# A change to a kernel

A Trainium2 kernel in raw Bass. Each change is traced through the code before it is run; then its result is given, and at the end why.

## The inputs

From the reference program:

~~~python
kernel_name = 'mk_seq_preln_d2_jaxref_r8_0fda52'
~~~

The reference program's inputs, by name, type and shape:

~~~text
L0_attn_x: float32 [2, 1024, 128]
L0_attn_norm_attn_w: float32 [128]
L0_attn_Wq: float32 [128, 128]
L0_attn_Wk: float32 [128, 32]
L0_attn_Wv: float32 [128, 32]
L0_attn_Wo: float32 [128, 128]
L0_attn_qn_w: float32 [8]
L0_attn_kn_w: float32 [8]
L0_attn_ssm_norm_w: float32 [128]
L0_attn_Wx: float32 [128, 320]
L0_attn_Wdt: float32 [64, 128]
L0_attn_bdt: float32 [128]
L0_attn_A_log: float32 [128, 128]
L0_attn_Dp: float32 [128]
L0_attn_Wsel: float32 [128, 128]
L0_attn_bsel: float32 [128]
L0_attn_sel_gate: float32 [128]
L0_attn_Wimp: float32 [128, 128]
L0_attn_bimp: float32 [128]
L0_attn_Wg: float32 [128, 128]
L0_attn_bg: float32 [128]
L0_attn_Wout: float32 [128, 128]
L0_attn_norm_ffn_w: float32 [128]
L0_attn_W1: float32 [128, 1024]
L0_attn_W2: float32 [512, 128]
L0_ffn_scores: float32 [512, 8]
L0_ffn_expert_weights: float32 [512, 2]
L0_ffn_expert_indices: int32 [512, 2]
L0_ffn_w1: float32 [8, 128, 512]
L0_ffn_w2: float32 [8, 512, 128]
L0_ffn_bias: float32 [128]
L1_attn_W_dq: float32 [32, 128]
L1_attn_W_uq: float32 [128, 32]
L1_attn_W_dkv: float32 [32, 128]
L1_attn_W_uk: float32 [128, 32]
L1_attn_W_uv: float32 [128, 32]
L1_attn_W_o: float32 [128, 128]
L1_ffn_w_r1: float32 [128, 32]
L1_ffn_b_r1: float32 [32]
L1_ffn_w_r2: float32 [32, 8]
L1_ffn_b_r2: float32 [8]
L1_ffn_w_h1: float32 [128, 32]
L1_ffn_b_h1: float32 [32]
L1_ffn_w_h2: float32 [32, 1]
L1_ffn_b_h2: float32 [1]
L1_ffn_expert_w1: float32 [8, 256, 64]
L1_ffn_expert_b1: float32 [8, 64]
L1_ffn_expert_w2: float32 [8, 64, 384]
L1_ffn_expert_b2: float32 [8, 384]
L1_ffn_w_s1: float32 [256, 64]
L1_ffn_b_s1: float32 [64]
L1_ffn_w_s2: float32 [64, 384]
L1_ffn_b_s2: float32 [384]
L1_ffn_shared_weight: float32 []
L1_ffn_w_f1: float32 [128, 256]
L1_ffn_b_f1: float32 [256]
L1_ffn_w_f2: float32 [256, 128]
L1_ffn_b_f2: float32 [128]
L1_ffn_integration_weight: float32 [128]
L1_ffn_mu: float32 [128]
~~~

## The kernel

This version passes the check below. Parts that the changes do not touch are left out, as marked.

~~~python
import numpy as np
import concourse.bass as bass
from concourse import mybir
from contextlib import ExitStack, contextmanager
F32 = mybir.dt.float32
BF16 = mybir.dt.bfloat16
I32 = mybir.dt.int32
ALU = mybir.AluOpType
ACT = mybir.ActivationFunctionType
AX = mybir.AxisListType
D = 128
BATCH, SEQ = 2, 1024
T = BATCH * SEQ
BLK = 512
NBLK = T // BLK
TILE = 128
NT = T // TILE
HEADS, KV, HD = 16, 4, 8
GROUPS = 4
N_STATE = 128
R_DT = 64
FF0 = 512
EXPERTS = 8
MOE_T = 512
EH = 64
BIG = 1.0e30
COLS = ["norm_attn_w", "ssm_norm_w", "bdt", "Dp", "bsel", "sel_gate", "bimp", "bg", "norm_ffn_w", "qn", "kn",
# ... lines 28 to 30 left out
MATS = {"ident": 128, "center": 128, "rot": 128, "mean128": 1, "stat_c": 32, "stat_q": 32, "stat_k": 32,
# ... lines 32 to 42 left out
class Core:
    def __init__(self, nc, ctx):
        self.nc, self.ctx = nc, ctx
        self.sem_ctx, self.sems, self.stale = ctx, [], []
        pairs = [ctx.enter_context(nc.psum_tensor(f"banks{2 * i}_{2 * i + 1}", [128, 2, BLK], F32)) for i in range(4)]
        self.pair = [p[:, :, :] for p in pairs]
# ... lines 49 to 51 left out
        self.cols = self.sb("cols", [128, len(COLS)])
        self.x = self.sb("x", [128, T])
        self.hn = self.sb("hn", [128, T])
    def sb(self, name, shape, dt=F32, ctx=None):
        return (ctx or self.ctx).enter_context(self.nc.sbuf_tensor(name, shape, dt))
    def sem(self, name):
        s = self.sem_ctx.enter_context(self.nc.semaphore(name))
        self.sems.append(s)
        return s
# ... lines 61 to 63 left out
        ctx = ExitStack()
# ... lines 65 to 73 left out
        for ctx, _ in self.stale:
# ... lines 75 to 80 left out
    def m(self, name, rows=128, lo=0, n=None):
        o = MOFF[name] + lo
        return self.mats[0:rows, o:o + (MATS[name] - lo if n is None else n)]
    def m_at(self, name, rows, cols=None):
        o = MOFF[name]
        cols = cols or slice(0, MATS[name])
# ... lines 87 to 92 left out
def linker(eng, sem):
    n = [0]
    def link(ins):
        n[0] += 1
        ins.then_inc(sem, 1)
# ... lines 98 to 101 left out
def sl(i, w=BLK):
    return slice(i * w, (i + 1) * w)
Q_ORDER = [0, 0, 0, 1, 1, 1, 2, 2, 2]
K_ORDER = [0, 1, 2] * 3
def attention(k, tag, q_lin, k_lin, k_heads, v, causal, attn_t, front, units, tok=None, residual=False,
# ... lines 107 to 113 left out
    KROWS = MROW + 3
    QT = SEQ // TILE
    UNITS = 2 * GROUPS
    CONSTS = 3 if causal else 1
    RING = 3
    with ExitStack() as ctx:
# ... lines 120 to 160 left out
        for place in range(2 * NE):
# ... lines 162 to 180 left out
        mparts_ready = [k.sem(f"{tag}_mparts_ready{h}") for h in range(2)]
# ... lines 182 to 189 left out
        normed = k.sem(f"{tag}_normed")
        own_dve = k.sem(f"{tag}_own_dve")
        own_norm = k.sem(f"{tag}_own_norm")
        final_turned = k.sem(f"{tag}_final_turned")
        final_copied = k.sem(f"{tag}_final_copied")
        vst = [k.sb(f"{tag}_vst{i}", [128, QT, nk, 32], F32, ctx) for i in range(2)]
        vst_cleared = k.sem(f"{tag}_vst_cleared")
# ... lines 197 to 202 stand in the diff
            eng.dma_start(ka[i % RING][HD * j:HD * j + HD, :, :], k_lin[K_ORDER[j], :, heads, sl(b, SEQ)])\
                .then_inc(loaded[i % 2], 16)
        with nc.Block() as block:
            @block.sync
            def _(sp):
                def load_part(i, p):
                    g, b = units[i]
                    if i == first_of[b]:
                        sp.wait_ge(front.sent[b][p], 32)
# ... lines 212 to 218 left out
                    for j in range(9):
                        if K_ORDER[j] == p:
                            load_k(sp, i, j)
                        if Q_ORDER[j] == p:
                            sp.dma_start(qa[i % RING][HD * j:HD * j + HD, :, :],
                                         q_lin[Q_ORDER[j], :, 4 * g:4 * g + 4, sl(b, SEQ)]).then_inc(loaded[i % 2], 16)
# ... lines 225 to 232 left out
                def mirror(i):
# ... lines 234 to 237 left out
                    sp.dma_start(ku[i % 2][64:128, :, :], ka[i % RING][0:64, :, BLK:SEQ]).then_inc(mirrored[i % 2], 16)
# ... lines 239 to 260 left out
            def _(pool):
# ... lines 262 to 264 left out
                nc.gpsimd.tensor_copy(ident_b[:, :], k.m("ident")).then_inc(const_ready, 1)
# ... lines 266 to 277 left out
            def _(pe):
                def kj(j):
                    return 0 if shared else j
                def max_unit(i, n):
# ... lines 282 to 286 left out
                    for lo in range(0, w, BLK):
# ... lines 288 to 293 left out
                        ins = nc.tensor.matmul(out[:, lo:hi], lhs, rhs, start=True, stop=not diag)
                        if diag:
                            ins = nc.tensor.matmul(out[:, w - TILE:w], ident_b[:, :], mask_qk[:, :], start=False,
                                                   stop=True)
                    ins.then_inc(max_scored, 1)
                def turn_max(i, half):
                    pe.wait_ge(mparts_ready[half], i + 1)
                    if i > 0:
                        pe.wait_ge(normed, 2 * i - 1 + half)
# ... lines 303 to 307 left out
                def exp_unit(i, s):
# ... lines 309 to 315 left out
                    for jj in range(2):
# ... lines 317 to 321 left out
                        ins = nc.tensor.matmul(out[:, c0:BLK], ka[i % RING][0:KROWS, kj(j), sl(kt, TILE)],
                                               qa[i % RING][0:KROWS, j, qb * BLK + c0:(qb + 1) * BLK], start=True,
                                               stop=not diag)
                        if diag:
                            ins = nc.tensor.matmul(out[:, c0:c0 + TILE], ident_b[:, :], mask_kq[:, :],
                                                   start=False, stop=True)
                        ins.then_inc(exp_scored, 1)
                def pv_quad(i, kt_slot, vstage, part):
# ... lines 330 to 337 left out
                    cols = slice(c0, mid) if part == 0 else slice(mid, BLK)
# ... lines 339 to 345 left out
                def turn_out(i, qb):
                    pe.wait_ge(osb_ready, 2 * i + qb + 1)
                    pe.wait_ge(normed, 2 * i + qb)
# ... lines 349 to 353 left out
                        last = nc.tensor.matmul(turned[:, sl(t, TILE)], osb[:, sl(t, TILE)], k.m("ident"),
                                                start=True, stop=True)
# ... lines 356 to 396 left out
                pe.wait_ge(normed, 16)
# ... lines 398 to 405 left out
            def _(act):
                def rows(i, half):
# ... lines 408 to 410 left out
                    nc.scalar.copy(mrow[:, half, :], turned[0:12, :]).then_inc(mrow_ready[half], 1)
                def out_copy(i, qb):
                    act.wait_ge(pv_done, NE * i + half_end[qb] + 1)
                    act.wait_ge(oturned, 2 * i + qb)
                    nc.scalar.copy(osb[:, :], out_acc[:, :]).then_inc(osb_ready, 1)
# ... lines 416 to 434 left out
                def stage(i):
# ... lines 436 to 440 left out
                    if i == first_of[b]:
                        front.v_wait(act, b)
                    heads = slice(g, g + 1) if shared else slice(4 * g, 4 * g + 4)
                    nc.scalar.copy(vst[i % 2][:, :, :, 0:HD], v[:, b * QT:(b + 1) * QT, heads, :]).then_inc(vstaged, 1)
# ... lines 445 to 452 left out
                for n in range(NBLK if not residual else 0):
                    act.wait_ge(final_turned, n + 1)
                    nc.scalar.copy(attn_t[:, sl(n)], k.bank[n % 2][:, :]).then_inc(final_copied, 1)
            @block.vector
            def _(dve):
                def link(ins, value, sem=own_dve):
                    ins.then_inc(sem, 1)
# ... lines 460 to 465 left out
                def combine(i, half):
# ... lines 467 to 476 left out
                    nc.vector.tensor_tensor(mp[:, :, 2, :], mr, mp[:, :, 1, :], ALU.subtract)\
                        .then_inc(mparts_ready[half], 1)
                    dve.wait_ge(mparts_ready[half], i + 1)
                def out_norm(i, qb):
                    dve.wait_ge(oturned, 2 * i + qb + 1)
                    dve.wait_ge(normed, 2 * i + qb)
# ... lines 483 to 486 left out
                    dst = attn_tok[:, t0:t0 + 4, sl(g, 32)].rearrange("p t (j c) -> p t j c", j=4)
                    nc.vector.tensor_tensor(dst, tv[:, :, :, 0:8],
                                            rden[:, :, :].unsqueeze(3).to_broadcast([128, 4, 4, 8]), ALU.mult)\
                        .then_inc(normed, 1)
# ... lines 491 to 516 left out
class HybridFront:
    Q_BANK = [0, 2, 1, 3]
    ROT_BANK = [1, 3, 6, 0]
    def __init__(self, k, d, ctx, scan, rall, sqc, v, attn_t):
        self.k, self.d = k, d
        self.scan, self.rall, self.sqc, self.v = scan, rall, sqc, v
# ... lines 523 to 527 left out
        self.wr = k.sb("wr", [128, 160], ctx=ctx)
        self.tq = scan.bt[:, :].rearrange("p (c t) -> p c t", c=2)
        self.tk = k.sb("rope_k", [128, 2, BLK], ctx=ctx)
        self.sqq = [scan.ct[:, sl(i)] for i in range(2)]
# ... lines 532 to 539 stand in the diff
        self.k_main, self.k_rest = (k.sb(f"front_work{i}", [128, BLK], ctx=ctx)[:, :] for i in range(2))
        self.tables_in = k.sem("front_tables_in")
        self.scaled = k.sem("front_scaled")
        self.fold_made = k.sem("front_fold_made")
# ... lines 544 to 571 left out
        self.kept = scan.kept
        self.scan_in = k.sem("front_scan_in")
        self.part_ready = [[k.sem(f"front_part_ready{h}{p}") for p in range(3)] for h in range(2)]
        self.sent = [[k.sem(f"front_sent{h}{p}") for p in range(3)] for h in range(2)]
    def send(self, sp, h, p):
        sp.wait_ge(self.part_ready[h][p], 2)
        sp.dma_start(self.d["q_lin"][p][:, sl(h, SEQ)], self.qparts[p][:, sl(h, SEQ)]).then_inc(self.sent[h][p], 16)
        sp.wait_ge(self.part_ready[h][p], 3)
        lin = self.d["k_lin"][p, 0:32, sl(h, SEQ)].rearrange("c (n t) -> n c t", n=2)
        sp.dma_start(lin, self.kparts[p][sl(h, 64), :]).then_inc(self.sent[h][p], 16)
# ... lines 582 to 589 left out
        load_part(0, 2)
    def sync_second(self, sp):
        for p in range(3):
            self.send(sp, 1, p)
# ... lines 594 to 605 stand in the diff
        nc, scan = self.k.nc, self.scan
        pool.wait_ge(self.part_ready[0][2], 3)
        pool.wait_ge(self.part_ready[1][2], 3)
        n = 0
# ... lines 610 to 615 stand in the diff
                        pool.wait_ge(kept, 16 * (n // 2))
                    x = scan.x_turned[:, 8 * b:8 * b + 8, channel:channel + 1].to_broadcast([128, 8, TILE])
                    nc.gpsimd.tensor_tensor(stage[:, :, :], scan.b_turned[:, 8 * b:8 * b + 8, :], x, ALU.mult)\
                        .then_inc(self.made_ahead, 1)
                    pool.wait_ge(self.made_ahead, n + 1)
                    pool.dma_start(self.d["ahead"][n], stage[:, :, :]).then_inc(kept, 16)
                    n += 1
        for i in range(2):
            pool.wait_ge(self.kept[i], 16 * (n // 2))
# ... lines 625 to 739 left out
    def scalar_first(self, act):
# ... lines 741 to 757 left out
        def highs(h):
            for i, b in enumerate((2 * h, 2 * h + 1)):
                act.wait_ge(self.unit_ready, 3 * h + i + 1)
                nc.scalar.copy(self.qparts[0][:, sl(b)], self.q_main[b]).then_inc(self.part_ready[h][0], 1)
            act.wait_ge(self.unit_ready, 3 * h + 3)
            rows = sl(h, 64)
            nc.scalar.copy(self.kparts[0][rows, :], self.k_main[rows, :]).then_inc(self.part_ready[h][0], 1)
        def middles(h, rest):
            for i, b in enumerate((2 * h, 2 * h + 1)):
                act.wait_ge(rest, i + 1)
                nc.scalar.copy(self.qparts[1][:, sl(b)], self.q_rest[b]).then_inc(self.part_ready[h][1], 1)
            act.wait_ge(rest, 3)
            rows = sl(h, 64)
            nc.scalar.copy(self.kparts[1][rows, :], self.k_rest[rows, :]).then_inc(self.part_ready[h][1], 1)
# ... lines 772 to 774 left out
        nc.scalar.copy(self.wkt[:, :], bank[4][0:32, 320:448]).then_inc(self.kturn_copied, 1)
# ... lines 776 to 781 left out
    def scalar_second(self, act):
# ... lines 783 to 785 left out
        nc.scalar.copy(self.rs_tok[:, :], k.bank[5][:, 0:NT]).then_inc(self.rs_copied, 1)
# ... lines 787 to 877 left out
    def vector_second(self, dve, n):
        k, nc = self.k, self.k.nc
        if n == 10:
            dve.wait_ge(self.v_made, 1)
            dve.wait_ge(self.rs_copied, 1)
            for j in range(4):
                nc.vector.tensor_tensor(self.v[:, :, :, :].rearrange("p (b j) g d -> p j b g d", j=4)[:, j],
                                        k.bank[6].rearrange("p (b j g d) -> p j b g d", b=NBLK, j=4, g=KV)[:, j],
                                        self.rs_tok[:, sl(j, 4)].unsqueeze(2).unsqueeze(3)
                                        .to_broadcast([128, NBLK, KV, HD]), ALU.mult)\
                .then_inc(self.v_taken, 1)
def by_head(lin):
    return lin.rearrange("p (h d) t -> p d h t", d=HD)
# ... lines 891 to 904 stand in the diff
        front = HybridFront(k, d, ctx, scan, rall, sqc, v, attn_t)
        attention(k, "attn0", by_head(d["q_lin"]), by_head(d["k_lin"][:, 0:32]), KV, v, False, attn_t, front,
                  [(g, b) for g in range(GROUPS) for b in range(2)], ssm_in, probs=sqc)
def prepare_scan(k, d, x_in, consts_in, rest_in, scan, hc, rall, sqc):
    with ExitStack() as ctx:
        prepare(k, d, ctx, x_in, consts_in, rest_in, scan, hc, rall, sqc)
# ... lines 911 to 917 stand in the diff
    sqc_ready = k.sem("prep_sqc")
    hc_ready = k.sem("prep_hc")
    stats_made = k.sem("prep_stats")
# ... lines 921 to 923 left out
    xn = k.sb("xn", [128, T], ctx=ctx)
    xg = k.sb("xg", [128, T], ctx=ctx)
    imp = k.sb("imp", [128, T], ctx=ctx)
    gate = k.sb("gate", [128, T], ctx=ctx)
# ... lines 928 to 934 stand in the diff
    bias_ready = k.sem("prep_bias")
    ones_set = k.sem("prep_ones")
    xn_ready = k.sem("prep_xn")
# ... lines 938 to 943 left out
    gate_ready = k.sem("prep_gate")
    bt_ready = k.sem("prep_bt")
    ct_ready = k.sem("prep_ct")
# ... lines 947 to 956 stand in the diff
    tables = k.sem("prep_tables")
    sent = k.sem("prep_sent")
    own_act = k.sem("prep_own_act")
    NB = NBLK
    order = [(what, b) for what in ("dr", "z", "sel") for b in range(NB)]
    for pair in ((0, 1), (2, 3)):
        order += [(what, b) for b in pair for what in ("B", "C")]
        order += [(what, b) for b in pair for what in ("imp", "g")]
        if pair[0] == 0:
            order += [("r1", b) for b in range(NB)]
    order += [("bturn", b) for b in range(NB)] + [("xturn", b) for b in range(NB)]
    place = {what: n for n, what in enumerate(order)}
# ... lines 969 to 972 left out
    with nc.Block() as block:
        @block.tensor
        def _(pe):
            def product(what, b):
# ... lines 977 to 981 left out
                if what == "dr":
                    pe.wait_ge(xn_ready, NB if b == 0 else b + 1)
                    ins = nc.tensor.matmul(out[0:R_DT, :], k.m("Wx", lo=0, n=R_DT), x, start=True, stop=True)
                elif what == "z":
                    pe.wait_ge(dr_ready, b + 1)
                    pe.wait_ge(ones_set, 1)
                    ins = nc.tensor.matmul(out[:, :], k.m("Wdt", R_DT + 1), dr[:, sl(b)], start=True, stop=True)
                elif what == "sel":
                    ins = nc.tensor.matmul(out[:, :], k.m("Wsel"), x, start=True, stop=True)
                elif what == "B":
                    ins = nc.tensor.matmul(out[:, :], k.m("Wx", lo=R_DT, n=N_STATE), x, start=True, stop=True)
                elif what == "C":
                    ins = nc.tensor.matmul(out[:, :], k.m("Wx", lo=R_DT + N_STATE, n=N_STATE), x, start=True, stop=True)
                elif what == "imp":
                    pe.wait_ge(xg_ready, b + 1)
                    ins = nc.tensor.matmul(out[:, :], k.m("Wimp"), xg[:, sl(b)], start=True, stop=True)
                elif what == "g":
                    ins = nc.tensor.matmul(out[:, :], k.m("Wg"), xg[:, sl(b)], start=True, stop=True)
                elif what == "r1":
                    rows = sl(b, 32)
                    ins = nc.tensor.matmul(out[:, :], k.m_at("spread_1", rows).to_broadcast([32, 128]), rall[rows, :],
                                           start=True, stop=True)
                else:
                    src = bt if what == "bturn" else gate
                    if what == "bturn":
                        pe.wait_ge(bt_ready, b + 1)
                    else:
                        pe.wait_ge(dtx_ready, b + 1)
                    for j in range(4):
                        ins = nc.tensor.transpose(out[:, sl(j, TILE)], src[:, sl(4 * b + j, TILE)], k.m("ident"))
                ins.then_inc(made, 1)
# ... lines 1013 to 1031 left out
        def _(act):
            link = linker(act, own_act)
            def ready(what, b):
                act.wait_ge(made, place[(what, b)] + 1)
                return bank_of(what, b)
# ... lines 1037 to 1044 left out
            nc.scalar.activation(a_neg, a_neg, ACT.Exp).then_inc(a_made, 1)
            for b in range(NB):
                out = ready("dr", b)
                nc.scalar.copy(dr[0:R_DT, sl(b)], out[0:R_DT, :]).then_inc(dr_ready, 1)
            for b in range(NB):
                out = ready("z", b)
                link(nc.scalar.activation(log1[:, sl(b)], out[:, :], ACT.Abs))
                link(nc.scalar.activation(log1[:, sl(b)], log1[:, sl(b)], ACT.Exp, scale=-1.0))
                nc.scalar.activation(log1[:, sl(b)], log1[:, sl(b)], ACT.Ln, bias=1.0).then_inc(logs_ready, 1)
            act.wait_ge(bias_ready, 1)
            for b in range(NB):
                out = ready("sel", b)
                nc.scalar.activation(xg[:, sl(b)], out[:, :], ACT.Sigmoid, bias=bsg[:, :], scale=k.c("sel_gate"))\
                    .then_inc(sel_ready, 1)
            for b in range(NB):
                out = ready("imp", b)
# ... lines 1061 to 1081 stand in the diff
                dve.wait_ge(made, place[(what, b)] + 1)
                return bank_of(what, b)
            link = linker(dve, own_dve)
            dve.wait_ge(consts_in, 32)
            nc.vector.tensor_tensor(bsg[:, :], k.c("bsel"), k.c("sel_gate"), ALU.mult).then_inc(bias_ready, 1)
            for b in range(NB):
                dve.wait_ge(sqc_ready, b + 1)
                nc.vector.tensor_copy(hc[:, sl(b)], k.bank[b][:, :]).then_inc(hc_ready, 1)
# ... lines 1090 to 1094 left out
            for b in range(NB):
                dve.wait_ge(spread, b + 1)
                dve.wait_ge(hc_ready, b + 1)
# ... lines 1098 to 1107 left out
            def gated(b):
                dve.wait_ge(imp_ready, b + 1)
                out = ready("B", b)
                nc.vector.tensor_tensor(bt[:, sl(b)], imp[:, sl(b)], out[:, :], ALU.mult).then_inc(bt_ready, 1)
                out = ready("C", b)
                nc.vector.tensor_tensor(ct[:, sl(b)], imp[:, sl(b)], out[:, :], ALU.mult).then_inc(ct_ready, 1)
            def input_of(b):
                dve.wait_ge(xs_ready, b + 1)
# ... lines 1116 to 1131 stand in the diff
                out = ready("r1", b)
                nc.vector.tensor_tensor(k.hn[:, sl(b)], hc[:, sl(b)], out[:, :], ALU.mult).then_inc(hn_ready, 1)
            input_of(0)
            input_of(1)
            gated(2)
# ... lines 1137 to 1146 stand in the diff
            pool.wait_ge(ones_set, 1)
            pool.wait_ge(consts_in, 32)
# ... lines 1149 to 1156 stand in the diff
                nc.gpsimd.tensor_tensor(gate[:, sl(b)], gate[:, sl(b)], xg[:, sl(b)], ALU.mult).then_inc(xs_ready, 1)
        @block.sync
        def _(sp):
# ... lines 1160 to 1186 stand in the diff
    dt = [k.sb(f"dt{i}", [128, SEQ], ctx=ctx) for i in range(4)]
    da = [k.sb(f"da{i}", [128, SEQ], ctx=ctx) for i in range(4)]
# ... lines 1189 to 1195 stand in the diff
    zeroed = k.sem("scan_zeroed")
# ... lines 1197 to 1209 stand in the diff
    y_taken = k.sem("scan_y_taken")
    AHEAD = 2
    UNITS = 16
    STEPS = D // UNITS
    y_bank = k.bank[0:2]
    def step_of(b, jj):
# ... lines 1216 to 1223 stand in the diff
    with nc.Block() as block:
        @block.sync
        def _(sp):
            def load(b, jj, n):
                row = dt_rows[bass.ds(32 * (n % 4) + 4 * jj + n // 4, 1), b * SEQ:(b + 1) * SEQ]
                u = UNITS * step_of(b, jj) + n
# ... lines 1230 to 1238 stand in the diff
                for n in range(UNITS):
                    load(b, 0, n)
                with sp.Fori(1, STEPS) as jj:
                    for n in range(UNITS):
                        load(b, jj, n)
        @block.tensor
        def _(pe):
            def fill(b, jj, n):
                s = step_of(b, jj)
                u = UNITS * s + n
                pair = k.pair[PAIR[n]]
                after(pe, state_ready, u + LAST_USE[n] + 1, u, -LAST_USE[n])
                if n in TURNED:
                    t = turned_index(b, jj, n)
                    buf = ut[TURNED.index(n) % 2]
                    for i in range(8):
                        pe.wait_ge(ut_ready, 8 * t + i + 1)
                        ins = nc.tensor.transpose(pair[:, i // 4, sl(i % 4, TILE)], buf[:, i, :], k.m("ident"))
# ... lines 1257 to 1279 stand in the diff
                                            skip_group_check=True)
                if h == 1:
                    last.then_inc(summed, 1)
            def open_sums():
                for h in range(2):
                    nc.tensor.matmul(y_bank[h][:, :], zero[:, :], zero[:, 0:1].to_broadcast([128, BLK]), start=True,
                                     stop=False, skip_group_check=True)
            def close_sums():
                for h in range(2):
                    last = nc.tensor.matmul(y_bank[h][:, :], zero[:, :], zero[:, 0:1].to_broadcast([128, BLK]),
                                            start=False, stop=True, skip_group_check=True)
                last.then_inc(y_done, 1)
            def step(b, jj, last):
                first = isinstance(jj, int) and jj == 0
                for n in range(UNITS):
                    if n % 2 == 1:
                        jp, h = n // 4 - 1, (n % 4) // 2
# ... lines 1297 to 1326 left out
        def _(act):
            nc.scalar.activation(k.warm[:, :], k.m("ident")[0:1, 0:1], ACT.Exp)
            def columns(b, jj):
# ... lines 1330 to 1333 left out
                nc.scalar.copy(a_now[:, :, :], src).then_inc(now_copied, 1)
                src = x_turned[:, 8 * b:8 * b + 8, :].rearrange("p t (g j) -> p t g j", g=4)
                nc.scalar.copy(x_now[:, :, :, :], src[:, :, :, bass.ds(4 * jj, 4)]).then_inc(now_copied, 1)
                act.wait_ge(now_copied, 2 * s + 2)
            def decay(b, jj, n):
                jp, g = n // 4, n % 4
# ... lines 1340 to 1342 left out
                act.wait_ge(dt_arrived[n % 4], 16 * (4 * s + jp + 1))
                nc.scalar.activation(da[n % 4][:, :], dt[n % 4][:, :], ACT.Exp, scale=a_now[:, g, jp:jp + 1])\
                    .then_inc(decay_ready, 1)
            def make_input(b, jj, n):
                jp, g = n // 4, n % 4
                t = turned_index(b, jj, n)
                after(act, ut_turned, t - 1, t, 2)
                for i in range(8):
                    nc.scalar.activation(ut[TURNED.index(n) % 2][:, i, :], b_turned[:, 8 * b + i, :], ACT.Copy,
                                         scale=x_now[:, i, g, jp:jp + 1]).then_inc(ut_ready, 1)
# ... lines 1353 to 1363 left out
        def _(dve):
            nc.vector.memset(zero[:, :], 0.0).then_inc(zeroed, 1)
            def unit(b, jj, n):
# ... lines 1367 to 1387 stand in the diff
                    cols = slice(b * SEQ + h * BLK, b * SEQ + (h + 1) * BLK)
                    last = nc.vector.scalar_tensor_tensor(ssm_in[:, cols], k.hn[:, cols], k.c("Dp"), y_bank[h][:, :],
                                                          ALU.mult, ALU.add)
                last.then_inc(y_taken, 1)
            for b in range(2):
                for n in range(UNITS):
# ... lines 1394 to 1401 left out
        def _(pool):
# ... lines 1403 to 1407 left out
            def unit(b, jj, n):
                s = step_of(b, jj)
                u = UNITS * s + n
                jp = n // 4
                if n % 4 == 0:
# ... lines 1413 to 1418 stand in the diff
            for b in range(2):
                for n in range(UNITS):
                    unit(b, 0, n)
                with pool.Fori(1, STEPS) as jj:
                    for n in range(UNITS):
                        unit(b, jj, n)
class MiddleFront:
# ... lines 1426 to 1429 left out
    def __init__(self, k, d, ctx, attn_t, ssm_in, v):
# ... lines 1431 to 1485 left out
        self.rest_ready = k.sem("mid_rest")
# ... lines 1487 to 1491 left out
        self.sent = [[k.sem(f"mid_sent{h}{p}") for p in range(3)] for h in range(2)]
# ... lines 1493 to 1499 left out
        self.rest = p[4:8]
# ... lines 1501 to 1510 left out
    def send(self, sp, h, p):
        sp.wait_ge(self.part_ready[h][p], 4)
        for which, lin in enumerate((self.d["q_lin"], self.d["k_lin"])):
            sp.dma_start(lin[p][:, sl(h, SEQ)], self.halves[h][which][p]).then_inc(self.sent[h][p], 16)
# ... lines 1515 to 1549 left out
    def before_ring(self, sp, slot):
        for p in range(3 if slot else 0):
            sp.wait_ge(self.sent[2 - slot][p], 32)
# ... lines 1553 to 1845 left out
    def vector_first(self, dve):
# ... lines 1847 to 1865 left out
        def token_weights():
# ... lines 1867 to 1877 left out
            wp, rest = self.wp, self.wrest
# ... lines 1879 to 1891 left out
        def add(i):
# ... lines 1893 to 1895 left out
            if b:
                ins = nc.vector.scalar_tensor_tensor(k.x[:, sl(b)], k.x[:, sl(b)], k.c("moe_bias"), bank[4 + i % 2][:, :],
                                                     ALU.add, ALU.add)
            else:
                ins = nc.vector.tensor_tensor(k.x[:, sl(b)], k.x[:, sl(b)], bank[4 + i % 2][:, :], ALU.add)
# ... lines 1901 to 1911 left out
        def normed(i, n, out, slot, sem):
# ... lines 1913 to 1915 left out
        self.keep, self.group_newton, self.normed = keep, group_newton, normed
# ... lines 1917 to 1990 left out
def latent_layer(k, d, attn_t, ssm_in):
    with ExitStack() as ctx:
        v = k.sb("v1", [128, NT, HEADS, HD], ctx=ctx)
        front = MiddleFront(k, d, ctx, attn_t, ssm_in, v)
# ... lines 1995 to 1997 left out
PICK_ROWS = 3 * EXPERTS + 3
# ... lines 1999 to 2001 left out
def refine(k, d, ctx, y):
# ... lines 2003 to 2022 left out
    sel = k.sb("route_sel", [PICK_ROWS, EXPERTS, EH], BF16, ctx)
# ... lines 2024 to 2034 left out
    gate = [k.retired(3 * BLK * i, 3 * BLK).rearrange("p (s f) -> p s f", f=BLK) for i in range(2)]
# ... lines 2036 to 2046 left out
    made = k.sem("control_made")
# ... lines 2048 to 2075 left out
    normed = k.sem("route_normed")
# ... lines 2077 to 2088 left out
    tables = k.sem("route_tables")
# ... lines 2090 to 2095 left out
    RING = WIDE + 2
# ... lines 2097 to 2109 left out
    def cols(u):
# ... lines 2111 to 2114 left out
    place = {g: n for n, g in enumerate(listed)}
# ... lines 2116 to 2128 left out
    with nc.Block() as block:
        @block.tensor
        def _(pe):
# ... lines 2132 to 2188 left out
            def ring(first, count):
                for n in range(first, first + count):
# ... lines 2191 to 2196 left out
                    ins = turn(out, b, r) if r < 2 else widen(out, b, r - 2)
                    ins.then_inc(ring_made, 1)
            def hidden(u, lo=0, hi=PAIRS + 1):
# ... lines 2200 to 2205 left out
                for p in range(lo, hi):
# ... lines 2207 to 2214 left out
                    ins = nc.tensor.matmul(out, lx, xi[:, cols(u)], start=True, stop=not second(u))
                    if second(u):
                        ins = nc.tensor.matmul(out, lv, v[:, cols(u)], start=False, stop=True)
# ... lines 2218 to 2433 left out
        def _(dve):
# ... lines 2435 to 2448 left out
            def choose():
                b_r2 = k.m("b_r2").unsqueeze(1).to_broadcast([128, 4, EXPERTS])
                for b in range(NBLK):
                    dve.wait_ge(logits_made, b + 1)
                    ins = nc.vector.tensor_tensor(lg[:, sl(b, 4), :], b_r2,
# ... lines 2454 to 2506 left out
            def read_beta(u):
# ... lines 2508 to 2516 left out
                nc.vector.tensor_scalar_sub(err[u % 2][:, :], xi[:, cols(u)], k.c("mu")).then_inc(err_ready, 1)
# ... lines 2518 to 2624 left out
        def _(pool):
            k.clear_stale(pool)
            def link(ins, value):
                ins.then_inc(tables, 1)
                pool.wait_ge(tables, value)
            link(nc.gpsimd.tensor_copy(ident_b[:, :], k.m("ident")), 1)
# ... lines 2631 to 2645 left out
            nc.gpsimd.tensor_tensor(b2w[:, :], b2_acc, b2, ALU.add).then_inc(tables, 1)
# ... lines 2647 to 2655 left out
def build_program(nc, d, y):
    with ExitStack() as ctx:
        k = Core(nc, ctx)
        scratch = {}
        for name, rows in (("q", HEADS), ("k", HEADS)):
            scratch[f"{name}_lin"] = nc.dram_tensor(f"{name}_lin", [3, rows * HD, T], BF16, kind="Internal").ap()
        scratch["dt_rows"] = nc.dram_tensor("dt_rows", [128, T], F32, kind="Internal").ap()
        d = {**d, **scratch}
# ... lines 2664 to 2672 stand in the diff
        ahead_kept = [k.sem(f"ahead_kept{i}") for i in range(2)]
        first = MOFF["eye96"]
        with nc.Block() as block:
            @block.scalar
            def _(act):
                act.dma_start(k.mats[:, 0:first], d["mats"][:, 0:first]).then_inc(consts_in, 16)
                act.dma_start(k.cols[:, :], d["cols"]).then_inc(consts_in, 16)
            @block.sync
            def _(sp):
                for h in range(2):
                    sp.dma_start(k.x[:, sl(h, SEQ)], d["x"][:, sl(h, SEQ)]).then_inc(x_in[h], 16)
                sp.dma_start(k.mats[:, first:], d["mats"][:, first:]).then_inc(rest_in, 16)
        with ExitStack() as layer:
            attn_t = k.sb("attn_t", [128, T], ctx=layer)
            ssm_in = k.sb("ssm_in", [128, T], ctx=layer)
            with ExitStack() as kept:
# ... lines 2689 to 2694 stand in the diff
                    with k.scope():
                        hybrid_attention(k, d, scan, rall, sqc, ssm_in, attn_t)
                with k.scope():
                    scan_whole(k, d, scan, ssm_in)
# ... lines 2699 to 2707 left out
def constants():
    i = np.arange(128)
    m = {"ident": np.eye(128), "center": np.eye(128) - 1.0 / D,
# ... lines 2711 to 2716 left out
         "eye96": i[:, None] % 32 == np.arange(32)[None], "iota8": np.tile(np.arange(8.0), (128, 1)),
# ... lines 2718 to 2733 left out
def lay_out(inp):
# ... lines 2735 to 2755 left out
    cols = np.zeros((128, len(COLS)), np.float32)
# ... lines 2757 to 2806 left out
~~~

## The check

Each version is built for the chip and then run in the instruction-level simulator with its race detector on. The run must end, and the outputs must be finite and agree with the reference within bounds. A version can fail by a data race, a semaphore race, a deadlock, NaN or inf, wrong values, a read of memory that it has not written, or a refusal by the build. The simulator fills memory that was never written with NaN and refuses most reads of bytes that still belong to an earlier tile.

## Change 1, to the kernel above

~~~diff
--- before.py
+++ after.py
@@ -197,6 +197,7 @@
         vstaged = k.sem(f"{tag}_vstaged")
         first_of = [min(i for i, u in enumerate(units) if u[1] == b) for b in range(2)]
         front.borrow(probs, qa, ka, ident_b, const_ready)
+        front.mparts_ready = mparts_ready
         def load_k(eng, i, j):
             g, b = units[i]
             heads = slice(g, g + 1) if shared else slice(4 * g, 4 * g + 4)
@@ -532,8 +533,9 @@
         self.sqk, self.y0 = scan.ct[:, sl(2)], scan.ct[:, sl(3)]
         self.ya = k.sb("norm_step", [128, BLK], ctx=ctx)
         self.rs_tok = k.sb("rs_tok", [128, NT], ctx=ctx)
-        self.qparts = [scan.xparts[:, i, :] for i in range(3)]
-        self.kparts = [scan.xparts[:, 3, sl(i)] for i in range(3)]
+        parts = k.sb("qk_parts", [128, 4, T], BF16, ctx)
+        self.qparts = [parts[:, i, :] for i in range(3)]
+        self.kparts = [parts[:, 3, sl(i)] for i in range(3)]
         self.stage = [k.sb(f"made_ahead{i}", [128, SEQ // TILE, TILE], ctx=ctx) for i in range(2)]
         self.q_main = [attn_t[:, sl(b)] for b in blocks(T)]
         self.q_rest = [self.stage[b // 2].rearrange("p t m -> p (t m)")[:, sl(b % 2)] for b in blocks(T)]
@@ -594,12 +596,7 @@
     def sync_third(self, sp):
         sp.wait_ge(self.unit_ready, 6)
         sp.dma_start(self.scan.ct[:, :], self.d["ct_kept"]).then_inc(self.scan_in, 16)
-        sp.dma_start(self.scan.bt[:, :], self.d["bt_kept"]).then_inc(self.scan_in, 16)
-        for p in range(3):
-            for g in range(4):
-                sp.dma_start(self.scan.xparts[32 * p:32 * p + 32, g, :], self.d["xparts_kept"][p, sl(g, 32), :])\
-                    .then_inc(self.scan_in, 16)
-        sp.wait_ge(self.scan_in, 16 * 14)
+        sp.wait_ge(self.scan_in, 16)
     def gpsimd_first(self, pool):
         self.k.clear_stale(pool)
     def gpsimd_third(self, pool):
@@ -610,6 +607,8 @@
         for b in range(2):
             for jj in range(D // 16):
                 for m in AHEAD_UNITS:
+                    if n >= 9 and n % 8 == 1:
+                        pool.wait_ge(self.mparts_ready[(n // 8 - 1) % 2], (n // 8 + 1) // 2)
                     channel = 32 * (m % 4) + 4 * jj + m // 4
                     stage, kept = self.stage[n % 2], self.kept[n % 2]
                     if n >= 2:
@@ -891,14 +890,11 @@
 class ScanInputs:
     def __init__(self, k, ctx, kept):
         self.kept = kept
-        self.bt = k.sb("bt", [128, T], ctx=ctx)
         self.ct = k.sb("ct", [128, T], ctx=ctx)
         self.b_turned = k.sb("b_turned", [128, NT, 128], ctx=ctx)
         self.x_turned = k.sb("x_turned", [128, NT, 128], ctx=ctx)
-        self.xparts = k.sb("xparts", [128, 4, T], BF16, ctx)
-        self.sel = k.sb("sel", [96, 32], BF16, ctx)
         self.a_neg = k.m("A_log")
-AHEAD_UNITS = [3, 5, 7, 11, 13, 15]
+AHEAD_UNITS = [1, 3, 5, 7, 9, 11, 13, 15]
 def hybrid_attention(k, d, scan, rall, sqc, ssm_in, attn_t):
     with ExitStack() as ctx:
         v = k.sb("v", [128, NT, KV, HD], ctx=ctx)
@@ -911,7 +907,7 @@
 def prepare(k, d, ctx, x_in, consts_in, rest_in, scan, hc, rall, sqc):
     nc = k.nc
     bt, ct, b_turned, x_turned = scan.bt, scan.ct, scan.b_turned, scan.x_turned
-    sel, a_neg = scan.sel, scan.a_neg
+    a_neg = scan.a_neg
     y0 = k.sb("prep_guess", [128, BLK], ctx=ctx)
     ya = k.sb("prep_step", [128, BLK], ctx=ctx)
     centred = k.sem("prep_centred")
@@ -928,7 +924,6 @@
     delta = k.sb("delta", [128, T], ctx=ctx)
     log1 = k.sb("log1", [128, T], ctx=ctx)
     dr = k.sb("dr", [R_DT + 1, T], ctx=ctx)
-    parts = [k.sb(f"xparts_lin{i}", [128, T], BF16, ctx) for i in range(3)]
     bsg = k.sb("bsg", [128, 1], ctx=ctx)
     made = k.sem("prep_made")
     spread = k.sem("prep_spread")
@@ -947,10 +942,6 @@
     hn_ready = k.sem("prep_hn")
     xs_ready = k.sem("prep_xs")
     dtx_ready = k.sem("prep_dtx")
-    high_ready = k.sem("prep_high")
-    rest_ready = k.sem("prep_rest")
-    middle_ready = k.sem("prep_middle")
-    low_ready = k.sem("prep_low")
     b_copied = k.sem("prep_b_copied")
     x_copied = k.sem("prep_x_copied")
     a_made = k.sem("prep_a")
@@ -1061,21 +1052,10 @@
                 nc.scalar.activation(imp[:, sl(b)], out[:, :], ACT.Sigmoid, bias=k.c("bimp")).then_inc(imp_ready, 1)
                 out = ready("g", b)
                 nc.scalar.activation(gate[:, sl(b)], out[:, :], ACT.Sigmoid, bias=k.c("bg")).then_inc(gate_ready, 1)
-            for b in range(NB):
-                act.wait_ge(dtx_ready, b + 1)
-                nc.scalar.copy(parts[0][:, sl(b)], gate[:, sl(b)]).then_inc(high_ready, 1)
-                if b == 0:
-                    continue
-                out = ready("bturn", b - 1)
-                nc.scalar.copy(b_turned[:, sl(b - 1, 4), :].rearrange("p t m -> p (t m)"), out[:, :])\
-                    .then_inc(b_copied, 1)
-            out = ready("bturn", NB - 1)
-            nc.scalar.copy(b_turned[:, sl(NB - 1, 4), :].rearrange("p t m -> p (t m)"), out[:, :]).then_inc(b_copied, 1)
-            for b in range(NB):
-                act.wait_ge(rest_ready, b + 1)
-                nc.scalar.copy(parts[1][:, sl(b)], log1[:, sl(b)]).then_inc(middle_ready, 1)
-                out = ready("xturn", b)
-                nc.scalar.copy(x_turned[:, sl(b, 4), :].rearrange("p t m -> p (t m)"), out[:, :]).then_inc(x_copied, 1)
+            for what, dst, copied in (("bturn", b_turned, b_copied), ("xturn", x_turned, x_copied)):
+                for b in range(NB):
+                    out = ready(what, b)
+                    nc.scalar.copy(dst[:, sl(b, 4), :].rearrange("p t m -> p (t m)"), out[:, :]).then_inc(copied, 1)
         @block.vector
         def _(dve):
             def ready(what, b):
@@ -1116,16 +1096,6 @@
                 dve.wait_ge(delta_ready, b + 1)
                 nc.vector.tensor_tensor(gate[:, sl(b)], gate[:, sl(b)], delta[:, sl(b)], ALU.mult)\
                     .then_inc(dtx_ready, 1)
-            def rest(b):
-                dve.wait_ge(high_ready, b + 1)
-                dve.wait_ge(dtx_ready, b + 1)
-                nc.vector.tensor_tensor(log1[:, sl(b)], gate[:, sl(b)], parts[0][:, sl(b)], ALU.subtract)\
-                    .then_inc(rest_ready, 1)
-            def low(b):
-                dve.wait_ge(middle_ready, b + 1)
-                dve.wait_ge(rest_ready, b + 1)
-                nc.vector.tensor_tensor(parts[2][:, sl(b)], log1[:, sl(b)], parts[1][:, sl(b)], ALU.subtract)\
-                    .then_inc(low_ready, 1)
             gated(0)
             gated(1)
             for b in range(NB):
@@ -1137,10 +1107,6 @@
             input_of(2)
             gated(3)
             input_of(3)
-            for b in range(NB):
-                rest(b)
-            for b in range(NB):
-                low(b)
         @block.gpsimd
         def _(pool):
             nc.gpsimd.memset(dr[R_DT:R_DT + 1, :], 1.0).then_inc(ones_set, 1)
@@ -1149,8 +1115,6 @@
             pool.wait_ge(a_made, 1)
             nc.gpsimd.tensor_scalar_mul(a_neg, a_neg, -1.0).then_inc(tables, 1)
             pool.wait_ge(tables, 1)
-            nc.gpsimd.tensor_copy(sel[:, :], k.m("eye96", 96)).then_inc(tables, 1)
-            pool.wait_ge(tables, 2)
             for b in range(NB):
                 pool.wait_ge(gate_ready, b + 1)
                 pool.wait_ge(xg_ready, b + 1)
@@ -1160,27 +1124,23 @@
             for h in range(2):
                 sp.wait_ge(delta_ready, 2 * h + 2)
                 sp.dma_start(d["dt_rows"][:, sl(h, SEQ)], delta[:, sl(h, SEQ)]).then_inc(sent, 16)
-            for ready, buf, kept in ((bt_ready, bt, "bt_kept"), (ct_ready, ct, "ct_kept")):
-                sp.wait_ge(ready, NB)
-                sp.dma_start(d[kept], buf[:, :]).then_inc(sent, 16)
-            for p, ready in enumerate((high_ready, middle_ready, low_ready)):
-                sp.wait_ge(ready, NB)
-                sp.dma_start(d["xparts_kept"][p], parts[p][:, :]).then_inc(sent, 16)
-            sp.wait_ge(sent, 16 * 7)
+            sp.wait_ge(ct_ready, NB)
+            sp.dma_start(d["ct_kept"], ct[:, :]).then_inc(sent, 16)
+            sp.wait_ge(sent, 16 * 3)
 def scan_whole(k, d, scan, ssm_in):
     with ExitStack() as ctx:
         scan_states(k, ctx, scan, d["dt_rows"], d["ahead"], ssm_in)
     k.free_stale()
 def scan_states(k, ctx, scan, dt_rows, ahead, ssm_in):
     nc = k.nc
-    bt, ct, b_turned, x_turned, xparts = scan.bt, scan.ct, scan.b_turned, scan.x_turned, scan.xparts
-    sel, a_neg = scan.sel, scan.a_neg
+    ct, b_turned, x_turned = scan.ct, scan.b_turned, scan.x_turned
+    a_neg = scan.a_neg
     free = k.m("Wx")
     one_band, x_now = free[:, 0:64], free[:, 64:192].rearrange("p (t g j) -> p t g j", g=4, j=4)
     a_now = free[:, 192:208].rearrange("p (g j) -> p g j", g=4)
     zero = k.m("Wdt")
-    SPREAD = [1, 9]
-    TURNED = [n for n in range(16) if n not in SPREAD + AHEAD_UNITS]
+    TURNED = [n for n in range(16) if n not in AHEAD_UNITS]
+    ON_DVE = 8
     NA = len(AHEAD_UNITS)
     PAIR = [1, 2, 3, 1, 2, 3, 1, 2, 3, 1, 2, 3, 1, 2, 3, 2]
     LAST_USE = [max(m for m in range(-16, n) if PAIR[m % 16] == PAIR[n]) - n for n in range(16)]
@@ -1189,7 +1149,7 @@
     st = [k.sb(f"st{i}", [128, SEQ], ctx=ctx) for i in range(4)]
     hc = [k.sb(f"hc{i}", [128, SEQ], ctx=ctx) for i in range(8)]
     ut = [k.sb(f"ut{i}", [128, 8, 128], ctx=ctx) for i in range(2)]
-    ua = [k.sb(f"ua{i}", [128, 8, 128], ctx=ctx) for i in range(3)]
+    ua = [k.sb(f"ua{i}", [128, 8, 128], ctx=ctx) for i in range(4)]
     col = [k.sb(f"onecol{i}", [128, 32], ctx=ctx) for i in range(2)]
     band_made = k.sem("scan_band_made")
     now_copied = k.sem("scan_now_copied")
@@ -1197,13 +1157,12 @@
     dt_arrived = [k.sem(f"scan_dt_arrived{i}") for i in range(4)]
     ut_ready = k.sem("scan_ut_ready")
     ut_turned = k.sem("scan_ut_turned")
-    ua_arrived = [k.sem(f"scan_ua_arrived{i}") for i in range(3)]
+    ua_arrived = [k.sem(f"scan_ua_arrived{i}") for i in range(4)]
     ua_turned = k.sem("scan_ua_turned")
-    dtx_spread = k.sem("scan_dtx_spread")
     decay_ready = k.sem("scan_decay_ready")
-    input_ready = k.sem("scan_input_ready")
     state_ready = k.sem("scan_state_ready")
     hc_ready = k.sem("scan_hc_ready")
+    hc_on_dve = k.sem("scan_hc_on_dve")
     summed = k.sem("scan_summed")
     col_ready = k.sem("scan_col_ready")
     y_done = k.sem("scan_y_done")
@@ -1216,8 +1175,8 @@
         return jj + STEPS * b if b else jj
     def turned_index(b, jj, n):
         return len(TURNED) * step_of(b, jj) + TURNED.index(n)
-    def spread_index(b, jj, n):
-        return len(SPREAD) * step_of(b, jj) + SPREAD.index(n)
+    def by_pool(s, n):
+        return (UNITS - 1) * s + n - (1 if n > ON_DVE else 0)
     def after(eng, sem, value, u, n):
         if not isinstance(u, int) or u >= n:
             eng.wait_ge(sem, value)
@@ -1230,9 +1189,9 @@
                 if n + 2 in AHEAD_UNITS:
                     q = AHEAD_UNITS.index(n + 2)
                     place = NA * step_of(b, jj) + q
-                    after(sp, ua_turned, place - 2, place, 3)
+                    after(sp, ua_turned, place - 3, place, 4)
                     source = ahead[bass.ds(NA * (jj + STEPS * b) + q, 1)].rearrange("n p t m -> (n p) t m")
-                    sp.dma_start(ua[q % 3][:, :, :], source).then_inc(ua_arrived[q % 3], 16)
+                    sp.dma_start(ua[q % 4][:, :, :], source).then_inc(ua_arrived[q % 4], 16)
                 after(sp, decay_ready, u - 3, u, 4)
                 sp.dma_start(dt[n % 4][:, :], row.to_broadcast([128, SEQ])).then_inc(dt_arrived[n % 4], 16)
             for b in range(2):
@@ -1257,23 +1216,18 @@
                         if i == 7:
                             ins.then_inc(ut_turned, 1)
                     return
-                if n in AHEAD_UNITS:
-                    q = AHEAD_UNITS.index(n)
-                    pe.wait_ge(ua_arrived[q % 3], 16 * (NA // 3 * s + q // 3 + 1))
-                    for i in range(8):
-                        ins = nc.tensor.transpose(pair[:, i // 4, sl(i % 4, TILE)], ua[q % 3][:, i, :], k.m("ident"))
-                    ins.then_inc(ua_turned, 1)
-                    return
-                w = sel[:, bass.ds(4 * jj + n // 4, 1)].to_broadcast([96, 128])
-                for h in range(2):
-                    cols = slice(b * SEQ + h * BLK, b * SEQ + (h + 1) * BLK)
-                    last = nc.tensor.matmul(pair[:, h, :], w, xparts[0:96, n % 4, cols], start=True, stop=True)
-                last.then_inc(dtx_spread, 1)
+                q = AHEAD_UNITS.index(n)
+                pe.wait_ge(ua_arrived[q % 4], 16 * (NA // 4 * s + q // 4 + 1))
+                for i in range(8):
+                    ins = nc.tensor.transpose(pair[:, i // 4, sl(i % 4, TILE)], ua[q % 4][:, i, :], k.m("ident"))
+                ins.then_inc(ua_turned, 1)
             def reduce(b, jj, jp, h):
                 s = step_of(b, jj)
                 if h == 0:
                     pe.wait_ge(col_ready, 4 * s + jp + 1)
-                    pe.wait_ge(hc_ready, UNITS * s + 4 * jp + 4)
+                    pe.wait_ge(hc_ready, by_pool(s, 4 * jp + 4))
+                    if jp == ON_DVE // 4:
+                        pe.wait_ge(hc_on_dve, s + 1)
                 for g in range(4):
                     last = nc.tensor.matmul(y_bank[h][32 * g:32 * g + 32, :], col[jp % 2][:, :],
                                             hc[(4 * jp + g) % 8][:, sl(h)], start=False, stop=False,
@@ -1367,21 +1321,22 @@
                 s = step_of(b, jj)
                 u = UNITS * s + n
                 pair = k.pair[PAIR[n]]
-                if n in SPREAD:
-                    made = spread_index(b, jj, n) + 1
-                    dve.wait_ge(dtx_spread, made)
-                    b_rows = bt[:, b * SEQ:(b + 1) * SEQ].rearrange("p (h t) -> p h t", h=2)
-                    nc.vector.tensor_tensor(pair[:, :, :], b_rows, pair[:, :, :], ALU.mult).then_inc(input_ready, 1)
-                    dve.wait_ge(input_ready, made)
-                elif n in AHEAD_UNITS:
+                if n in AHEAD_UNITS:
                     dve.wait_ge(ua_turned, NA * s + AHEAD_UNITS.index(n) + 1)
                 else:
                     dve.wait_ge(ut_turned, turned_index(b, jj, n) + 1)
                 dve.wait_ge(decay_ready, u + 1)
-                after(dve, hc_ready, u - 3, u, 4)
+                after(dve, hc_ready, by_pool(s, n - 3), u, 4)
+                if n == ON_DVE + 4:
+                    dve.wait_ge(hc_on_dve, s + 1)
                 nc.vector.tensor_tensor_scan(st[n % 4][:, :], da[n % 4][:, :],
                                              pair[:, :, :].rearrange("p h t -> p (h t)"), 0.0,
                                              ALU.mult, ALU.add).then_inc(state_ready, 1)
+                if n == ON_DVE:
+                    dve.wait_ge(state_ready, u + 1)
+                    dve.wait_ge(summed, 4 * s + n // 4 - 1)
+                    nc.vector.tensor_tensor(hc[n % 8][:, :], st[n % 4][:, :], ct[:, b * SEQ:(b + 1) * SEQ], ALU.mult)\
+                        .then_inc(hc_on_dve, 1)
             def take_sums(b):
                 dve.wait_ge(y_done, b + 1)
                 for h in range(2):
@@ -1413,6 +1368,8 @@
                     after(pool, summed, 4 * s + jp - 1, u, 8)
                     one_at_j = one_band[:, bass.ds(jj * -4 + (31 - jp), 32)]
                     nc.gpsimd.tensor_copy(col[jp % 2][:, :], one_at_j).then_inc(col_ready, 1)
+                if n == ON_DVE:
+                    return
                 pool.wait_ge(state_ready, u + 1)
                 nc.gpsimd.tensor_tensor(hc[n % 8][:, :], st[n % 4][:, :], ct[:, b * SEQ:(b + 1) * SEQ], ALU.mult)\
                     .then_inc(hc_ready, 1)
@@ -2664,9 +2621,7 @@
         x_in = [k.sem(f"x_arrived{h}") for h in range(2)]
         consts_in = k.sem("consts_arrived")
         rest_in = k.sem("weights_arrived")
-        for name in ("bt", "ct"):
-            scratch[f"{name}_kept"] = nc.dram_tensor(f"{name}_kept", [128, T], F32, kind="Internal").ap()
-        scratch["xparts_kept"] = nc.dram_tensor("xparts_kept", [3, 128, T], BF16, kind="Internal").ap()
+        scratch["ct_kept"] = nc.dram_tensor("ct_kept", [128, T], F32, kind="Internal").ap()
         scratch["ahead"] = nc.dram_tensor("ahead", [T // SEQ * D // 16 * len(AHEAD_UNITS), 128, SEQ // TILE, TILE], F32,
                                           kind="Internal").ap()
         d = {**d, **scratch}
@@ -2689,6 +2644,7 @@
                 scan = ScanInputs(k, kept, ahead_kept)
                 with ExitStack() as normed:
                     rall = k.sb("norms", [128, BLK], ctx=normed)
+                    scan.bt = k.sb("bt", [128, T], ctx=normed)
                     sqc = [k.sb(f"centred_squares{i}", [128, 2, BLK], ctx=normed) for i in range(2)]
                     with k.scope():
                         prepare_scan(k, d, x_in, consts_in, rest_in, scan, ssm_in, rall, sqc)
~~~

### Trace

1. The hunks in order.
- attention: `front.mparts_ready = mparts_ready`.
- HybridFront: q/k parts move from `scan.xparts` to a new tile `qk_parts`, [128,4,T] BF16.
- `sync_third`: reloads only `ct`, and waits `scan_in` 16.
- `gpsimd_third`: new wait on `mparts_ready` at n = 9, 17, ...
- ScanInputs: `bt`, `xparts` and `sel` removed. `AHEAD_UNITS` becomes the eight odd units, 1 included.
- prepare: `parts`, `rest`, `low`, `sel` and their semaphores removed. The scalar copies are regrouped and `sent` waits 48.
- scan_states: `SPREAD` removed, `ON_DVE = 8`, `ua` ring of 4, `by_pool`, `hc_on_dve`, new load/fill counts, and the product of unit 8 moved to the vector engine.
- build_program: scratch tensors removed, `scan.bt` allocated under `normed`.

2. Is `front.mparts_ready` set before use? It is assigned ahead of `with nc.Block()`, so the pool body sees it. For n = 9, `n // 8 - 1` = 0, index 0, value 1. n = 17: index 1, value 1. n = 25: index 0, value 2. The last, n = 121: index 14 % 2 = 0, value 16 // 2 = 8. `combine(i, half)` increments once per unit, since it waits `i + 1` afterwards, and i reaches 7, so 8 is reachable. Nothing printed makes the vector engine wait on this pool work during attention.

3. Do the q/k parts lose space or lifetime? The new tile is 4 * 2048 * 2 = 16384 bytes per partition, as `xparts` was. It lives in the attention context while `xparts` lived longer. The sends wait on `part_ready`, and the `sent` semaphores guard the loads. In the scan, 8192 bytes of `bt` and 16384 of `xparts` go and one `ua` tile of 4096 arrives. Space falls.

4. `bt` is written in prepare, turned there, and reused as `tq` in attention. `normed` encloses both calls. The printed scan no longer names `bt`, so dropping its reload loses nothing. `scan_in` now has one DMA of 16, matching its wait.

5. prepare's removed waits include `high_ready`, `middle_ready`, `low_ready`, `rest_ready`, and `dtx_ready` on the scalar engine. The copies now follow `ready("bturn", b)` and `ready("xturn", b)`, which wait on `made`. Tensor still waits `bt_ready` and `dtx_ready` before transposing. `sent` has two `dt_rows` stores and one `ct` store: 48. `order` lists all bturn then all xturn, the order of the new copies. The bank recycling lines 977 to 981 are left out.

6. Pool counts in the scan: 15 products per step. `by_pool(s, m)` = 15s + m, less 1 past 8, counts pool units below m. reduce jp = 0 waits 15s + 4; jp = 2 waits 15s + 11 plus `hc_on_dve` s + 1; jp = 3 waits 15s + 15. The scan of unit n waits for unit n-4: n = 0 gives 15s - 3, which is units 0 to 12 of the step before, 12 products on 15(s-1). n = 12 gives 15s + 8, plus `hc_on_dve` for `st[0]`. All match.

7. Does the vector product at unit 8 race on `hc[0]`? It waits `state_ready` u + 1 for its own scan, then `summed` 4s + 1. That is reduce jp = 0 of this step, the reader of unit 0's `hc[0]`. The next writer, pool's unit 0 of step s + 1, waits `summed` 4s + 3, whose matmuls followed `hc_on_dve`. The printed counts order it. Both inputs are full-height SBUF tiles, so they share a start quadrant.

8. `TURNED` = even units, eight as before. For the ahead tiles, NA = 8 and the ring is 4, so place p reuses p - 4 and needs `ua_turned` p - 3. Arrival target: 16 * (2s + q // 4 + 1). The arithmetic assumes every q from 0 to 7 is loaded.

9. Is every q loaded? The sync code keeps `if n + 2 in AHEAD_UNITS:` with `q = AHEAD_UNITS.index(n + 2)`, and calls `load(b, 0, n)` and `load(b, jj, n)` only for `n in range(UNITS)`, so n + 2 runs 2 to 17. n = 1 loads unit 3 (q = 1), n = 3 unit 5 (q = 2), n = 5 unit 7 (q = 3), n = 7 unit 9 (q = 4), n = 9 unit 11, n = 11 unit 13, n = 13 unit 15 (q = 7). n = 15 gives 17, not in the list. Unit 1, q = 0, would need n = -1. The old list began at 3, so n = 1 covered its first entry. Line numbers 1227 to 1238 are all accounted for, so no hidden load sits in this sync body.

10. What follows at s = 0? Tensor's fill of unit 1: q = 0, `pe.wait_ge(ua_arrived[0], 16 * (2*0 + 0 + 1))`, that is 16. The only printed increments of `ua_arrived[0]` are q = 0 (never issued) and q = 4, issued at sync n = 7. There, place = 4 and `after(sp, ua_turned, place - 3, place, 4)` passes its test 4 >= 4, so sync waits `ua_turned` >= 1. The first increment of `ua_turned` follows an ahead fill, and in unit order that is fill(1), which is waiting on `ua_arrived[0]`. Tensor waits for sync and sync waits for tensor.

11. Could anything slip past? The fill order (lines 1297 on) is left out, but the vector engine takes unit 1 on `ua_turned` >= 1 and the PSUM pairs are reused in unit order, which points to fills in order. Even then, fill(1) cannot complete without that load. Units 3, 5 and 7 land in `ua[1]`, `ua[2]`, `ua[3]` on other semaphores and do not help. Vector stops at unit 1, the decays stop once their buffers wait on `state_ready`, and pool stops at its unit 1 product.

12. Weighing: the attention and prepare changes close on the printed lines, as do the vector product and its counts. The missing load of unit 1 is certain on every schedule and stops the scan in its first step, before any output. It shows as waits that never end, since the arrival wait keeps tensor from reading the unwritten `ua[0]`. The forecast is a deadlock between sync's `ua_turned` wait and tensor's `ua_arrived[0]` wait.

Verdict before the run: it deadlocks (chance of passing: 4 in 100).

### Result

The version deadlocked.

~~~text
DeadlockException: Deadlock detected!
simulate(): machine quiescent with 49 timeline(s) still parked — deadlock:
  core 0 I-10292: parked on SemWait { wait: SyncWait { sync_type: semaphore, id: 224, ant_name: Some("scan_ua_turned"), wait_mode: sem_ge_imm, wait_value: Some(1), wait_reg: None }, receive_overhead_ns: 11 }
  core 0 I-10869: parked on SemWait { wait: SyncWait { sync_type: semaphore, id: 226, ant_name: Some("scan_state_ready"), wait_mode: sem_ge_imm, wait_value: Some(2), wait_reg: None }, receive_overhead_ns: 35 }
  core 0 I-6996: parked on SemWait { wait: SyncWait { sync_type: semaphore, id: 224, ant_name: Some("scan_ua_turned"), wait_mode: sem_ge_imm, wait_value: Some(1), wait_reg: None }, receive_overhead_ns: 0 }
[cut]
~~~

## Trying a fix

Steps 9 and 10 found this. Both `scan_ua_turned` waits for 1 fit sync's place 4 and vector's unit 1; `scan_state_ready` 2 fits pool's unit 1. The cut text hides tensor's line. Looking one unit ahead instead of two reaches every odd unit.

~~~diff
--- before.py
+++ after.py
@@ -1187,6 +1187,6 @@
                 row = dt_rows[bass.ds(32 * (n % 4) + 4 * jj + n // 4, 1), b * SEQ:(b + 1) * SEQ]
                 u = UNITS * step_of(b, jj) + n
-                if n + 2 in AHEAD_UNITS:
-                    q = AHEAD_UNITS.index(n + 2)
+                if n + 1 in AHEAD_UNITS:
+                    q = AHEAD_UNITS.index(n + 1)
                     place = NA * step_of(b, jj) + q
                     after(sp, ua_turned, place - 3, place, 4)
~~~

With n from 0 to 15, n + 1 meets units 1 to 15, so each step issues eight loads, two per `ua` tile, matching 16 * (2s + q // 4 + 1). Place 4 is now loaded at n = 8 and waits for unit 1's turn, which its load at n = 0 allows. Place 8s waits for 8s - 3, an earlier turn. No tile is added. A fault in later steps or left-out lines could still show, but the other printed counts close. Chance of passing: 87 in 100.

The patched version passed the check.

The run confirms that loading unit n + 1 cures the fault in the simulator; the patched version was not run on a chip. Each ahead load is now issued one iteration nearer its use, so some prefetch distance is given up. By the printed counts, keeping `n + 2` with a separate load of unit 1 at the start of each step should also do; that was not run.

## Why change 1 failed

The deciding rule comes from the code: a count that an engine waits for must be reached by increments of instructions that are really issued and do not themselves depend on that wait. Here the awaited count of `ua_arrived[0]` needs the DMA of unit 1, which is never issued. Before the change the list began at unit 3, so a look-ahead of two inside `range(UNITS)` reached every entry. The Trainium skill's page on debugging hangs gives an unsatisfiable set of semaphore waits as a usual cause, so a chip would hang too (not run).

The trace in hindsight. Step 9 decided it, by listing which `n` loads which unit and finding none for unit 1; step 10 turned that into a cycle of waits. Both hold. Recounted: `mparts_ready` index 0, value 8 at n = 121; 12 pool products for units 0 to 12; 15s + 8 at unit 12; three stores for `sent`. Step 11 leans on the left-out fill order and on the left-out decay waits, and step 5 leaves the bank recycling open. The failing run settles the missing load, and the patched version, which keeps the eight odd units, the regrouped copies and the unit 8 product, shows that they meet this check in the simulator.

To carry over. When a list of prefetched units changes and the loader looks a fixed distance ahead inside a bounded loop, write down which iteration loads each entry, and check that the first entry is not below that distance, or that something else loads it.
